# Placement of the skip term (Ds times the convolved input) within the four-direction scan of layer 0

A Trainium2 kernel in Tile, reviewed for correctness before it was run.

## The reference

~~~python
import numpy as np
import jax
import jax.numpy as jnp
def _softmax(x, axis=-1):
    return jax.nn.softmax(x, axis=axis)
def _gelu(x):
    return jax.nn.gelu(x, approximate=True)
def _silu(x):
    return jax.nn.silu(x)
def _sigmoid(x):
    return jax.nn.sigmoid(x)
def _layernorm(x, axis=-1, eps=1e-5):
    m = jnp.mean(x, axis=axis, keepdims=True)
    v = jnp.var(x, axis=axis, keepdims=True)
    return (x - m) / jnp.sqrt(v + eps)
def _scatter_add(tgt, idx, src, axis=0):
    return tgt.at[idx].add(src)
def _segment_sum(src, seg, n):
    return jax.ops.segment_sum(src, seg, n)
kernel_name = 'mk_conv_attn_hybrid_d2_conv_nhwc128_221a8e'
def setup_inputs(seed: int = 0):
    np.random.seed(seed)
    _w = jnp.asarray
    def _rec_inputs():
        import jax
        import jax.numpy as jnp
        _gk = jax.random.key(seed)
        x = -0.0009438 + 1 * jax.random.normal(jax.random.fold_in(_gk, 1), (4, 48, 48, 128), jnp.float32)
        return x
    x = _rec_inputs()
    def _L0_conv_setup():
        import jax, jax.numpy as jnp
        import numpy as np
        from jax import lax
        B, H, W, C = (4, 48, 48, 128)
        D_INNER, D_STATE, DT_RANK, K = (256, 16, 8, 4)
        key = jax.random.key(seed)
        ks = jax.random.split(key, 8)
        d, N, R = (D_INNER, D_STATE, DT_RANK)
        f32 = jnp.float32
        return {'x': jax.random.normal(ks[0], (B, H, W, C), f32), 'in_proj_w': jax.random.normal(ks[1], (2 * d, C), f32) * C ** (-0.5), 'conv_w': jax.random.normal(ks[2], (d, 1, 3, 3), f32) / 3.0, 'conv_b': jnp.zeros((d,), f32), 'x_proj_w': jax.random.normal(ks[3], (K, R + 2 * N, d), f32) * d ** (-0.5), 'dt_proj_w': jax.random.normal(ks[4], (K, d, R), f32) * R ** (-0.5), 'dt_proj_b': jax.random.uniform(ks[5], (K, d), f32, -4.0, -2.0), 'A_logs': jnp.broadcast_to(jnp.log(jnp.arange(1, N + 1, dtype=f32)), (K * d, N)).copy(), 'Ds': jnp.ones((K * d,), f32), 'norm_g': jnp.ones((d,), f32), 'norm_b': jnp.zeros((d,), f32), 'out_proj_w': jax.random.normal(ks[6], (C, d), f32) * d ** (-0.5)}
    _L0_conv_all = _L0_conv_setup()
    _L0_conv_in = {k: v for k, v in _L0_conv_all.items() if k in ('in_proj_w', 'conv_w', 'conv_b', 'x_proj_w', 'dt_proj_w', 'dt_proj_b', 'A_logs', 'Ds', 'norm_g', 'norm_b', 'out_proj_w', )}
    del _L0_conv_all
    def _L1_attn_setup():
        import jax, jax.numpy as jnp
        import numpy as np
        TEMPERATURE = 1.0
        key = jax.random.key(seed)
        x = jax.random.normal(key, (4, 4096, 128), dtype=jnp.float32)
        return {'x': x}
    _L1_attn_all = _L1_attn_setup()
    _L1_attn_in = {k: v for k, v in _L1_attn_all.items() if k in ()}
    del _L1_attn_all
    def _L1_ffn_setup():
        import jax, jax.numpy as jnp
        import numpy as np
        PADDED_SL = 8192
        TEMPERATURE = 1.0
        SIGMA_POW = 0.25
        def _stu_conv(phi, u, n):
            b, sl, d = u.shape
            sgn = jnp.where(jnp.arange(sl) % 2 == 0, 1.0, -1.0).astype(u.dtype)
            sgn3 = sgn[None, :, None]
            Vf = jnp.fft.rfft(phi, n=n, axis=0)
            Uf_p = jnp.fft.rfft(u, n=n, axis=1)
            Uf_m = jnp.fft.rfft(u * sgn3, n=n, axis=1)
            U_plus = jnp.fft.irfft(Vf[None, :, :, None] * Uf_p[:, :, None, :], n=n, axis=1)[:, :sl]
            U_minus = jnp.fft.irfft(Vf[None, :, :, None] * Uf_m[:, :, None, :], n=n, axis=1)[:, :sl]
            U_minus = U_minus * sgn[None, :, None, None]
            return (U_plus, U_minus)
        def _compute_spectral(u, sigma, phi, Mpp, Mpm):
            U_plus, U_minus = _stu_conv(phi, u, PADDED_SL)
            s = sigma ** SIGMA_POW
            out = jnp.einsum('btkd,k,kde->bte', U_plus, s, Mpp)
            out = out + jnp.einsum('btkd,k,kde->bte', U_minus, s, Mpm)
            return out
        def _compute_ar_u(Mu, u):
            sl = u.shape[1]
            out = jnp.zeros(u.shape[:2] + (Mu.shape[-1],), dtype=u.dtype)
            for i in range(Mu.shape[0]):
                ui = jnp.pad(u, ((0, 0), (i, 0), (0, 0)))[:, :sl]
                out = out + jnp.einsum('btd,de->bte', ui, Mu[i])
            return out
        def _stu(u, sigma, phi, Mu, Mpp, Mpm):
            return _compute_spectral(u, sigma, phi, Mpp, Mpm) + _compute_ar_u(Mu, u)
        key = jax.random.key(seed)
        ks = jax.random.split(key, 8)
        b, sl, d, K, k_u = (2, 4096, 128, 16, 3)
        x = jax.random.normal(ks[0], (b, sl, d), dtype=jnp.float32)
        sigma = jax.random.uniform(ks[1], (K,), dtype=jnp.float32, minval=0.001, maxval=1.0)
        phi = jax.random.normal(ks[2], (sl, K), dtype=jnp.float32) / np.sqrt(sl)
        M_u = jax.random.normal(ks[3], (4, k_u, d, d), dtype=jnp.float32) * 0.02
        M_phi_plus = jax.random.normal(ks[4], (4, K, d, d), dtype=jnp.float32) * 0.02
        M_phi_minus = jax.random.normal(ks[5], (4, K, d, d), dtype=jnp.float32) * 0.02
        log_weights = jnp.ones((4,), dtype=jnp.float32)
        u01 = jax.random.uniform(ks[6], (4,), dtype=jnp.float32, minval=1e-06, maxval=1.0 - 1e-06)
        gumbel = -jnp.log(-jnp.log(u01))
        return {'x': x, 'sigma': sigma, 'phi': phi, 'M_u': M_u, 'M_phi_plus': M_phi_plus, 'M_phi_minus': M_phi_minus, 'log_weights': log_weights, 'gumbel': gumbel}
    _L1_ffn_all = _L1_ffn_setup()
    _L1_ffn_in = {k: v for k, v in _L1_ffn_all.items() if k in ('sigma', 'phi', 'M_u', 'M_phi_plus', 'M_phi_minus', 'log_weights', 'gumbel', )}
    del _L1_ffn_all
    return {
        "x": x,
        "L0_conv_in_proj_w": _L0_conv_in["in_proj_w"],
        "L0_conv_conv_w": _L0_conv_in["conv_w"],
        "L0_conv_conv_b": _L0_conv_in["conv_b"],
        "L0_conv_x_proj_w": _L0_conv_in["x_proj_w"],
        "L0_conv_dt_proj_w": _L0_conv_in["dt_proj_w"],
        "L0_conv_dt_proj_b": _L0_conv_in["dt_proj_b"],
        "L0_conv_A_logs": _L0_conv_in["A_logs"],
        "L0_conv_Ds": _L0_conv_in["Ds"],
        "L0_conv_norm_g": _L0_conv_in["norm_g"],
        "L0_conv_norm_b": _L0_conv_in["norm_b"],
        "L0_conv_out_proj_w": _L0_conv_in["out_proj_w"],
        "L1_ffn_sigma": _L1_ffn_in["sigma"],
        "L1_ffn_phi": _L1_ffn_in["phi"],
        "L1_ffn_M_u": _L1_ffn_in["M_u"],
        "L1_ffn_M_phi_plus": _L1_ffn_in["M_phi_plus"],
        "L1_ffn_M_phi_minus": _L1_ffn_in["M_phi_minus"],
        "L1_ffn_log_weights": _L1_ffn_in["log_weights"],
        "L1_ffn_gumbel": _L1_ffn_in["gumbel"],
    }
def reference(x, L0_conv_in_proj_w, L0_conv_conv_w, L0_conv_conv_b, L0_conv_x_proj_w, L0_conv_dt_proj_w, L0_conv_dt_proj_b, L0_conv_A_logs, L0_conv_Ds, L0_conv_norm_g, L0_conv_norm_b, L0_conv_out_proj_w, L1_ffn_sigma, L1_ffn_phi, L1_ffn_M_u, L1_ffn_M_phi_plus, L1_ffn_M_phi_minus, L1_ffn_log_weights, L1_ffn_gumbel):
    import jax
    import jax.numpy as jnp
    def _L0_conv_ref(x, in_proj_w, conv_w, conv_b, x_proj_w, dt_proj_w, dt_proj_b, A_logs, Ds, norm_g, norm_b, out_proj_w):
        import jax, jax.numpy as jnp
        import numpy as np
        from jax import lax
        B, H, W, C = (4, 48, 48, 128)
        D_INNER, D_STATE, DT_RANK, K = (256, 16, 8, 4)
        B, H, W, C = x.shape
        d = in_proj_w.shape[0] // 2
        K = x_proj_w.shape[0]
        N = A_logs.shape[1]
        R = x_proj_w.shape[1] - 2 * N
        L = H * W
        xz = jnp.einsum('bhwc,ec->bhwe', x, in_proj_w)
        xin, z = jnp.split(xz, 2, axis=-1)
        xc = jnp.transpose(xin, (0, 3, 1, 2))
        xc = lax.conv_general_dilated(xc, conv_w, (1, 1), [(1, 1), (1, 1)], feature_group_count=d, dimension_numbers=('NCHW', 'OIHW', 'NCHW'))
        xc = jax.nn.silu(xc + conv_b[None, :, None, None])
        x0 = xc.reshape(B, d, L)
        x1 = jnp.transpose(xc, (0, 1, 3, 2)).reshape(B, d, L)
        xs = jnp.stack([x0, x1, x0[..., ::-1], x1[..., ::-1]], axis=1)
        x_dbl = jnp.einsum('bkdl,kcd->bkcl', xs, x_proj_w)
        dts_r, Bs, Cs = (x_dbl[:, :, :R], x_dbl[:, :, R:R + N], x_dbl[:, :, R + N:])
        dts = jnp.einsum('bkrl,kdr->bkdl', dts_r, dt_proj_w)
        dt = jax.nn.softplus(dts + dt_proj_b[None, :, :, None])
        A = -jnp.exp(A_logs).reshape(K, d, N)
        dt_t = jnp.moveaxis(dt, -1, 0)
        u_t = jnp.moveaxis(xs, -1, 0)
        B_t = jnp.moveaxis(Bs, -1, 0)
        C_t = jnp.moveaxis(Cs, -1, 0)
        def step(h, inp):
            dt_l, u_l, B_l, C_l = inp
            dA = jnp.exp(dt_l[..., None] * A)
            h = h * dA + (dt_l * u_l)[..., None] * B_l[:, :, None, :]
            y = jnp.einsum('bkdn,bkn->bkd', h, C_l)
            return (h, y)
        h0 = jnp.zeros((B, K, d, N), x.dtype)
        _, ys = lax.scan(step, h0, (dt_t, u_t, B_t, C_t))
        ys = jnp.moveaxis(ys, 0, -1)
        ys = ys + Ds.reshape(1, K, d, 1) * xs
        y = ys[:, 0] + ys[:, 2][..., ::-1]
        y1 = ys[:, 1] + ys[:, 3][..., ::-1]
        y = y + jnp.transpose(y1.reshape(B, d, W, H), (0, 1, 3, 2)).reshape(B, d, L)
        y = jnp.transpose(y, (0, 2, 1))
        mu = jnp.mean(y, -1, keepdims=True)
        var = jnp.var(y, -1, keepdims=True)
        y = (y - mu) * lax.rsqrt(var + 1e-05) * norm_g + norm_b
        y = y.reshape(B, H, W, d) * jax.nn.silu(z)
        return jnp.einsum('bhwd,cd->bhwc', y, out_proj_w)
    def _L1_attn_ref(x):
        import jax, jax.numpy as jnp
        import numpy as np
        TEMPERATURE = 1.0
        attn = jnp.einsum('bnd,bmd->bnm', x / TEMPERATURE, x)
        attn = jax.nn.softmax(attn, axis=-1)
        out = jnp.einsum('bnm,bmd->bnd', attn, x)
        return out
    def _L1_ffn_ref(x, sigma, phi, M_u, M_phi_plus, M_phi_minus, log_weights, gumbel):
        import jax, jax.numpy as jnp
        import numpy as np
        PADDED_SL = 8192
        TEMPERATURE = 1.0
        SIGMA_POW = 0.25
        def _stu_conv(phi, u, n):
            b, sl, d = u.shape
            sgn = jnp.where(jnp.arange(sl) % 2 == 0, 1.0, -1.0).astype(u.dtype)
            sgn3 = sgn[None, :, None]
            Vf = jnp.fft.rfft(phi, n=n, axis=0)
            Uf_p = jnp.fft.rfft(u, n=n, axis=1)
            Uf_m = jnp.fft.rfft(u * sgn3, n=n, axis=1)
            U_plus = jnp.fft.irfft(Vf[None, :, :, None] * Uf_p[:, :, None, :], n=n, axis=1)[:, :sl]
            U_minus = jnp.fft.irfft(Vf[None, :, :, None] * Uf_m[:, :, None, :], n=n, axis=1)[:, :sl]
            U_minus = U_minus * sgn[None, :, None, None]
            return (U_plus, U_minus)
        def _compute_spectral(u, sigma, phi, Mpp, Mpm):
            U_plus, U_minus = _stu_conv(phi, u, PADDED_SL)
            s = sigma ** SIGMA_POW
            out = jnp.einsum('btkd,k,kde->bte', U_plus, s, Mpp)
            out = out + jnp.einsum('btkd,k,kde->bte', U_minus, s, Mpm)
            return out
        def _compute_ar_u(Mu, u):
            sl = u.shape[1]
            out = jnp.zeros(u.shape[:2] + (Mu.shape[-1],), dtype=u.dtype)
            for i in range(Mu.shape[0]):
                ui = jnp.pad(u, ((0, 0), (i, 0), (0, 0)))[:, :sl]
                out = out + jnp.einsum('btd,de->bte', ui, Mu[i])
            return out
        def _stu(u, sigma, phi, Mu, Mpp, Mpm):
            return _compute_spectral(u, sigma, phi, Mpp, Mpm) + _compute_ar_u(Mu, u)
        T = x.shape[1]
        outs = []
        for i, frac in enumerate((1, 2, 4, 8)):
            xi = x[:, :T // frac]
            si = _stu(xi, sigma, phi, M_u[i], M_phi_plus[i], M_phi_minus[i])
            si = jnp.pad(si, ((0, 0), (0, T - si.shape[1]), (0, 0)))
            outs.append(si)
        y_soft = jax.nn.softmax((log_weights + gumbel) / TEMPERATURE)
        y_hard = jax.nn.one_hot(jnp.argmax(y_soft), 4, dtype=y_soft.dtype)
        weights = y_hard - jax.lax.stop_gradient(y_soft) + y_soft
        stacked = jnp.stack(outs, axis=-1)
        return jnp.sum(stacked * weights, axis=-1)
    def _gn(v, G=32, eps=1e-5):
        B_, H_, W_, C_ = v.shape
        g = v.reshape(B_, H_, W_, G, C_ // G)
        m = jnp.mean(g, axis=(1, 2, 4), keepdims=True)
        s = jnp.var(g, axis=(1, 2, 4), keepdims=True)
        return ((g - m) / jnp.sqrt(s + eps)).reshape(v.shape)
    def _ln_c(v, eps=1e-6):
        m = jnp.mean(v, axis=-1, keepdims=True)
        s = jnp.var(v, axis=-1, keepdims=True)
        return (v - m) / jnp.sqrt(s + eps)
    def _ln_t(v, eps=1e-5):
        m = jnp.mean(v, axis=-1, keepdims=True)
        s = jnp.var(v, axis=-1, keepdims=True)
        return (v - m) / jnp.sqrt(s + eps)
    def _to_tokens(v):
        B_, H_, W_, C_ = v.shape
        return v.reshape(B_, H_ * W_, C_)
    def _from_tokens(t, like):
        return t.reshape(like.shape)
    x = x + _L0_conv_ref(_gn(x), L0_conv_in_proj_w, L0_conv_conv_w, L0_conv_conv_b, L0_conv_x_proj_w, L0_conv_dt_proj_w, L0_conv_dt_proj_b, L0_conv_A_logs, L0_conv_Ds, L0_conv_norm_g, L0_conv_norm_b, L0_conv_out_proj_w)
    t = _to_tokens(x)
    t = t + _L1_attn_ref(_ln_t(t))
    t = t + _L1_ffn_ref(_ln_t(t), L1_ffn_sigma, L1_ffn_phi, L1_ffn_M_u, L1_ffn_M_phi_plus, L1_ffn_M_phi_minus, L1_ffn_log_weights, L1_ffn_gumbel)
    x = _from_tokens(t, x)
    return x
~~~

## The kernel before

This version deadlocked:

~~~text
DeadlockException: Deadlock detected!
Tile yr1_0_0_0_27193 (needed by I-27195, InstDMACopy from kernel.py::291) is waiting for a slot of tag 'yr' of pool 'l0' (bufs=4); all of that tag's slots are held by yr1_0_1_0_26252, yr1_0_1_1_26253, yr1_2_1_0_26256, yr1_2_1_1_26257.
Tile xr1_0_27413 (needed by I-27414, InstDMACopy from kernel.py::297) is waiting for a slot of tag 'xe' of pool 'l0' (bufs=1); all of that tag's slots are held by xr1_1_26839.
Tile xw2_31_26778 (needed by I-26779, InstDMACopy from kernel.py::143) is waiting for a slot of tag 'xt' of pool 'l0' (bufs=2); all of that tag's slots are held by xw2_15_26556, xw2_23_26679.
Tile tt0_14_0_30861 (needed by I-30863, InstDMACopy from kernel.py::744) is waiting for a slot of tag 'tt' of pool 'st' (bufs=4); all of that tag's slots are held by tt0_12_0_28892, tt0_12_1_28893, tt0_13_0_28898, tt0_13_1_28899.
Tile G0_14_30859 (needed by I-30860, InstDMACopy from kernel.py::740) is waiting for a slot of tag 'G' of pool 'st' (bufs=2); all of that tag's slots are held by G0_12_28890, G0_13_28896.
Tile xc2_0_26176 (needed by I-26437, InstTensorTensor from kernel.py::211) is waiting for a slot of tag 'xc0' of pool 'l0' (bufs=1); all of that tag's slots are held by xc1_0_12654.
Tile xc2_1_26177 (needed by I-26456, InstTensorTensor from kernel.py::211) is waiting for a slot of tag 'xc1' of pool 'l0' (bufs=1); all of that tag's slots are held by xc1_1_12655.
[cut]
~~~

Parts that the change does not touch are left out, as marked.

~~~python
from collections import deque
from contextlib import ExitStack
import concourse.bass as bass
import concourse.tile as tile
from concourse import mybir
from concourse.masks import make_identity
from concourse._compat import with_exitstack
F32 = mybir.dt.float32
AF = mybir.ActivationFunctionType
ALU = mybir.AluOpType
AX = mybir.AxisListType
PSUM = bass.MemoryType.PSUM
DRAM = bass.MemoryType.DRAM
P = 128
B, H, W, C = 4, 48, 48, 128
L = H * W
NJ = L // 256
NT = L // P
D, NS, R, K = 256, 16, 8, 4
NH = D // P
CH = 384
NC = L // CH
NB = CH // P
RW = CH // W
KF = 16
NF = 4
LA = L // 2
SEGS = [(0, 144, 3), (144, 288, 2), (288, 576, 1), (576, 1152, 0)]
LN_EXP_SET = 6
SHIFT = -64.0
RATE = 0.7
NCB = 5
NEAR = 2 * CH + 1
FAR = 2 * NCB * (P + 1)
TT = FAR + CH + 1
SB = 10
HEAD_PE = {n for n in range(NS) if n % 8 not in (0, 3, 6)}
HEAD_C = {(n, 1) for n in range(NS) if n % 8 != 7}
BODY_C = set()
PAIRS = [set(), set(), {0, 2, 4, 6}, {0, 2, 4, 6}]
FAST = {(3, k) for k in range(0, KF, 2)} | {(2, k) for k in range(10, KF, 2)}
AHEAD = 6
TAPS_PE = 2
ZSTEP = 16
YBACK = 10
PREP = 2
NBC = 5
LAG = 7
@with_exitstack
def hybrid_kernel(ctx: ExitStack, tc: tile.TileContext, a: dict, out: bass.AP):
    nc = tc.nc
    const = ctx.enter_context(tc.tile_pool(name="const", bufs=1))
    l0 = ctx.enter_context(tc.tile_pool(name="l0", bufs=1))
    st = ctx.enter_context(tc.tile_pool(name="st", bufs=1))
    dram = ctx.enter_context(tc.tile_pool(name="dram", bufs=1, space=DRAM))
    psum = ctx.enter_context(tc.tile_pool(name="psum", bufs=1, space=PSUM))
    nc.scalar.add_instruction(mybir.InstLoadActFuncSet(
        name=nc.get_next_instruction_name(), act_func_set_id=LN_EXP_SET))
    def bank(name):
        return psum.tile([P, 512], F32, tag="as", name=name, bufs=3)
    def scratch(name):
        return psum.tile([P, 512], F32, tag="da", name=name, bufs=3)
    ident = const.tile([P, P], F32, name="ident")
    make_identity(nc, ident)
    mhalf = const.tile([P, NT], F32, name="mhalf")
    nc.vector.memset(mhalf, -0.5)
    shift = const.tile([P, 1], F32, name="shift")
# ... lines 68 to 71 left out
    def load(name, shape, src):
        t = const.tile(shape, F32, name=name)
# ... lines 74 to 80 left out
    A = load("A", [P, K, NH, NS], a["A_logs"].rearrange("(k h p) n -> p k h n", p=P, h=NH))
# ... lines 82 to 87 left out
    dsum = const.tile([P, NH], F32, name="dsum")
# ... lines 89 to 91 left out
    skip = const.tile([P, NH, P], F32, name="skip")
    for h in range(NH):
        nc.vector.tensor_scalar_mul(skip[:, h], ident, dsum[:, h:h + 1])
    ones = const.tile([P, 1], F32, name="ones")
    nc.vector.tensor_add(ones, ident[:, R:R + 1], ident[:, 64 + R:65 + R])
    gmean = const.tile([P, C // 4, 4], F32, name="gmean")
# ... lines 98 to 103 left out
    carry = const.tile([P, NH, NS], F32, name="carry")
    xpad = [const.tile([P, RW + 2, W + 2], F32, name=f"xpad{i}") for i in range(2)]
    for t in xpad:
        nc.vector.memset(t, 0.0)
    t_d = [dram.tile([L, C], F32, name=f"t{b}") for b in range(B)]
    comb_d = dram.tile([KF * 2, 3 * NCB, 2 * P], F32, name="comb_d")
    y_d = [dram.tile([L, D], F32, name=f"y{i}_d") for i in range(3)]
    G_d = dram.tile([KF, P, 2, NF, C], F32, name="G_d")
    Gu_d = dram.tile([P, 3, NF, C], F32, name="Gu_d")
# ... lines 113 to 119 left out
    spare = [st.tile([P, NJ, 2, C], F32, tag="xn", bufs=2, name=f"spare{q}").rearrange("p J f c -> p (J f c)")
# ... lines 121 to 124 left out
    dAs = [st.tile([P, NJ, 2, C], F32, tag="t", name="dAs0").rearrange("p J f c -> p (J f c)"),
           st.tile([P, L + 2], F32, tag="xnT", name="dAs1"), st.tile([P, L], F32, tag="acc", name="dAs2")]
# ... lines 127 to 138 left out
    def x_columns(b, lo, hi, space, name):
        n = (hi - lo) * W
        J = 3 if n == CH else 4
        xt = l0.tile([P, 4, C], F32, tag="xt", bufs=2, name=f"x{name}{b}_{lo}")[:n // J, :J]
# ... lines 143 to 147 left out
    def x_normed(b, g, *rows):
        ps = x_columns(b, *rows)
        x = l0.tile([P, (RW + 2) * W], F32, tag="xn", bufs=2, name=f"xn{rows[-1]}{b}_{rows[0]}")[:, :ps.shape[1]]
        nc.scalar.activation(x, ps, AF.Identity, scale=g[:, 3:4], bias=g[:, 4:5])
        return x
    def prologue(b):
        zs_d = dram.tile([P, NH, L], F32, tag="zs", bufs=2, name=f"zs{b}")
        xc = [l0.tile([P, H, W], F32, tag=f"xc{h}", name=f"xc{b}_{h}") for h in range(NH)]
        begun[b] = xc, zs_d
        firsts[b] = {}
        xd_d[b] = [dram.tile([P, L], F32, tag=f"xd{q}", bufs=2, name=f"xd{b}_{q}") for q in range(2)]
        stats = l0.tile([P, NC, 6], F32, tag="gst", name=f"gst{b}")
# ... lines 160 to 162 left out
        mv = l0.tile([P, 2], F32, tag="gmv", name=f"gmv{b}")
        nc.vector.bn_aggr(mv, stats)
        g = l0.tile([P, 5], F32, tag="gg", name=f"gg{b}")
# ... lines 166 to 177 left out
        if b == 0:
            dg = st.tile([P, TT], F32, tag="tt", bufs=4, name="dg")[:, :9 * P].rearrange("p (t c) -> p t c", t=9)
            for t in range(9):
                nc.scalar.mul(dg[:, t], ident, cw[:, 0, t:t + 1])
        for c in range(NC):
            for h in range(NH):
# ... lines 184 to 196 left out
                v = l0.tile([P, CH], F32, tag="w", bufs=3, name=f"v{b}_{h}_{c}")
# ... lines 198 to 208 left out
                e = l0.tile([P, CH], F32, tag="e", bufs=2, name=f"se{b}_{h}_{c}")
# ... lines 210 to 224 left out
    def gate(b, g, zs_d):
        for c in range(NC):
            x = x_normed(b, g, c * RW, (c + 1) * RW, scratch, "z")
            for h in range(NH):
                ps = scratch(f"z{b}_{h}_{c}")
                nc.tensor.matmul(ps[:, :CH], win[:, D + h * P:D + (h + 1) * P], x, start=True, stop=True)
                v = l0.tile([P, CH], F32, tag="w", bufs=3, name=f"zv{b}_{h}_{c}")
                nc.scalar.copy(v, ps[:, :CH])
                e = l0.tile([P, CH], F32, tag="e", bufs=2, name=f"ze{b}_{h}_{c}")
# ... lines 234 to 237 left out
    def x_proj(b, q, c):
# ... lines 239 to 243 left out
        xd = l0.tile([P, CH], F32, tag="yt", bufs=3, name=f"xd{b}_{q}_{c}")
# ... lines 245 to 251 left out
    def prep(b, k, c, res):
        q, r0 = k % 2, 64 * (k // 2)
        cs = slice(c * CH, (c + 1) * CH)
        xr = l0.tile([P, CH], F32, tag="xr", bufs=2, name=f"xr{b}_{k}_{c}")[r0:r0 + R + 1]
        nc.sync.dma_start(xr, xd_d[b][q][r0:r0 + R + 1, cs])
        yield
        for h in range(NH):
            ps = scratch(f"dt{b}_{k}_{c}_{h}")
            nc.tensor.matmul(ps[:, :CH], dtw[r0:r0 + R + 1, q, h * P:(h + 1) * P], xr, start=True, stop=True)
            e = l0.tile([P, CH], F32, tag="e", bufs=2, name=f"e{b}_{k}_{c}_{h}")
            nc.scalar.activation(e, ps[:, :CH], AF.Abs)
            r = l0.tile([P, CH], F32, tag="w", bufs=3, name=f"r{b}_{k}_{c}_{h}")
            nc.scalar.activation(r, ps[:, :CH], AF.Relu)
            nc.scalar.activation(e, e, AF.Exp, scale=-1.0)
            u = l0.tile([P, CH], F32, tag="u", bufs=2, name=f"u{b}_{k}_{c}_{h}")
            nc.vector.tensor_scalar_add(u, e, 1.0)
            w = l0.tile([P, CH], F32, tag="w", bufs=3, name=f"w{b}_{k}_{c}_{h}")
            nc.vector.scalar_tensor_tensor(w, u, 1.0, e, ALU.subtract, ALU.subtract)
            nc.vector.tensor_tensor(w, r, w, ALU.subtract)
            dt = l0.tile([P, CH], F32, tag=f"dt{h}", bufs=2, name=f"dt{b}_{k}_{c}_{h}")
            nc.scalar.activation(dt, u, AF.Ln)
            nc.gpsimd.tensor_tensor(dt, dt, w, ALU.add)
            du = l0.tile([P, CH], F32, tag=f"du{h}", bufs=2, name=f"du{b}_{k}_{c}_{h}")
            nc.gpsimd.tensor_tensor(as3(du), as3(dt), in_order(begun[b][0][h], k, c), ALU.mult)
            res[h] = dt, du, take(duTs) if b == 0 else None
            yield
        if b == 0:
            yield
            for h in range(NH):
                ps = scratch(f"dut{b}_{k}_{c}_{h}")
                for j in range(NB):
                    transpose(ps[:, j * P:(j + 1) * P], res[h][1][:, j * P:(j + 1) * P])
                nc.scalar.copy(res[h][2], ps[:, :CH])
                yield
    def y_rows(i, c, h):
        return y_d[i].rearrange("(j p) (h d) -> p h j d", p=P, h=NH)[:, h, c * NB:(c + 1) * NB]
    def y_back(b, i, c):
        yr = [l0.tile([P, CH], F32, tag="yr", bufs=4, name=f"yr{b}_{i}_{c}_{h}") for h in range(NH)]
        for h in range(NH):
            nc.sync.dma_start(yr[h].rearrange("p (j d) -> p j d", j=NB), y_rows(i, c, h))
        return yr
    def epilogue(b, c, y, others, zs_d):
        cs = slice(c * CH, (c + 1) * CH)
        rows = slice(c * NB, (c + 1) * NB)
        xt = l0.tile([P, NB, C], F32, tag="xe", name=f"xr{b}_{c}")
        nc.sync.dma_start(xt, a["x"][b].rearrange("(j p) c -> p j c", p=P)[:, rows])
        pl = []
        for h in range(NH):
            yl = l0.tile([P, CH], F32, tag="yt", bufs=3, name=f"yl{b}_{c}_{h}")
            nc.vector.tensor_tensor(yl, y[h][:, :CH], others[0][h], ALU.add)
            nc.gpsimd.tensor_tensor(yl, yl, others[1][h], ALU.add)
            pl.append(yl)
        yield
        mv = l0.tile([P, NB, 2], F32, tag="emv", bufs=2, name=f"emv{b}_{c}")
        for j in range(NB):
            stats = l0.tile([P, NH, 6], F32, tag="est", bufs=2, name=f"est{b}_{c}_{j}")
            for h in range(NH):
                nc.vector.bn_stats(stats[:, h], pl[h][:, j * P:(j + 1) * P])
            nc.vector.bn_aggr(mv[:, j], stats)
        rs = l0.tile([P, NB], F32, tag="ers", bufs=2, name=f"ers{b}_{c}")
        nc.vector.tensor_scalar_add(rs, mv[:, :, 1], 1e-5)
        nc.gpsimd.tensor_tensor(rs, rs, mhalf[:, :NB], ALU.pow)
        yield
        zs = [l0.tile([P, CH], F32, tag="e", bufs=2, name=f"zr{b}_{c}_{h}") for h in range(NH)]
        yg = []
        for h in range(NH):
            nc.sync.dma_start(zs[h], zs_d[:, h, cs])
            for j in range(NB):
                js = slice(j * P, (j + 1) * P)
                nc.vector.tensor_scalar(pl[h][:, js], pl[h][:, js], mv[:, j, 0:1], rs[:, j:j + 1],
                                        ALU.subtract, ALU.mult)
            ps = scratch(f"eb{b}_{c}_{h}")
            for j in range(NB):
                transpose(ps[:, j * P:(j + 1) * P], pl[h][:, j * P:(j + 1) * P])
            g = l0.tile([P, CH], F32, tag="u", bufs=2, name=f"yg{b}_{c}_{h}")
            nc.scalar.activation(g, ps[:, :CH], AF.Identity, scale=ng[:, h:h + 1], bias=nb[:, h:h + 1])
            nc.gpsimd.tensor_tensor(g, g, zs[h], ALU.mult)
            yg.append(g)
            yield
        ps = scratch(f"eo{b}_{c}")
        for j in range(NB):
            for h in range(NH):
                nc.tensor.matmul(ps[:, j * C:(j + 1) * C], yg[h][:, j * P:(j + 1) * P], ow[:, h, :],
                                 start=(h == 0), stop=(h == NH - 1))
        xf = xt.rearrange("p j c -> p (j c)")
        nc.vector.tensor_tensor(xf, xf, ps[:, :NB * C], ALU.add)
        nc.sync.dma_start(t_d[b].rearrange("(j p) c -> p j c", p=P)[:, rows], xt)
        yield
    ORDER = [(k, c) for k in (0, 1, 3, 2) for c in (range(NC) if k < 2 else reversed(range(NC)))]
    def unit(b, k, c, n, h, dt, du, duT, bB, bC, dB):
        name = f"{b}_{k}_{c}_{n}_{h}"
        rev = k >= 2
        first, last = (NC - 1, 0) if rev else (0, NC - 1)
        pool_c = on_pool(b, n, h)
        if dB is not None:
            dA = take(dAs)
            s = psum.tile([P, 512], F32, tag="as", bufs=3, name=f"s{name}")[:, :CH]
            for j in range(NB):
                js = slice(j * P, (j + 1) * P)
                nc.tensor.matmul(s[:, js], duT[:, js], dB[:, j], start=True, stop=True)
        else:
            dA = psum.tile([P, 512], F32, tag="da", bufs=3, name=f"h{name}")[:, :CH]
            s = l0.tile([P, CH], F32, tag="s", bufs=SB, name=f"s{name}")
            nc.gpsimd.tensor_tensor(s, du, bB, ALU.mult)
        nc.scalar.activation(dA, dt, AF.Exp, scale=A[:, k, h, n:n + 1])
        in_sbuf, in_psum = (dA, s) if dB is not None else (s, dA)
        hs = in_sbuf if pool_c else in_psum
        init = 0.0 if c == first else carry[:, h, n:n + 1]
        way = slice(None, None, -1 if rev else 1)
        nc.vector.tensor_tensor_scan(hs[:, way], dA[:, way], s[:, way], init, ALU.mult, ALU.add)
        end = 0 if rev else CH - 1
        if pool_c:
            if c != last:
                nc.vector.tensor_copy(carry[:, h, n:n + 1], hs[:, end:end + 1])
            nc.gpsimd.tensor_tensor(hs, hs, bC, ALU.mult)
        else:
            nc.vector.tensor_tensor(in_sbuf, hs, bC, ALU.mult)
            if c != last:
                nc.scalar.copy(carry[:, h, n:n + 1], hs[:, end:end + 1])
        return in_sbuf
    def layer0():
        side, ahead = deque(), deque()
        def step(queue):
            while queue:
                try:
                    next(queue[0])
                    return
                except StopIteration:
                    queue.popleft()
        def finish(queue):
            while queue:
                step(queue)
        waiting, ends, side_y = [], [], [None] * NH
        def add_up(keep):
            while len(waiting) > keep:
                s, y, h, start, stop, more = waiting.pop(0)
                for j in range(NB):
                    transpose(y[:, j * P:(j + 1) * P], s[:, j * P:(j + 1) * P], start and j == 0,
                              stop and j == NB - 1)
                if start and more is not None:
                    for j in range(NB):
                        nc.tensor.matmul(y[:, j * P:(j + 1) * P], more[:, j * P:(j + 1) * P], skip[:, h],
                                         start=False, stop=False)
                if stop:
                    ends.pop(0)(h)
        def end_of(b, k, c, y, others):
            def end(h):
                if k == ORDER[-1][0]:
                    side_y[h] = y[h]
                    if h == NH - 1:
                        side.append(epilogue(b, c, list(side_y), others, begun[b][1]))
                    return
                yt = l0.tile([P, CH], F32, tag="yt", bufs=3, name=f"yt{b}_{k}_{c}_{h}")
                if k < 2:
                    nc.scalar.copy(yt, y[h][:, :CH])
                    nc.sync.dma_start(y_rows(k, c, h), yt.rearrange("p (j d) -> p j d", j=NB))
                    return
                nc.vector.tensor_tensor(yt, y[h][:, :CH], others[0][h], ALU.add)
                by_column = y_d[2].rearrange("(r w) (h d) -> w r h d", w=W, h=NH)
                for i in range(RW):
                    for j in range(NB):
                        lo, hi = max(i * H, j * P), min((i + 1) * H, (j + 1) * P)
                        if lo < hi:
                            nc.sync.dma_start(by_column[c * RW + i, lo - i * H:hi - i * H, h],
                                              yt[lo - j * P:hi - j * P, j * P:(j + 1) * P])
            return end
        start0 = prologue(0)
        for _ in range(NC + 1 + AHEAD * NH):
            next(start0)
        ahead.append(start0)
        for b in range(B):
            xc = begun[b][0]
            ready = None
            for i, (k, c) in enumerate(ORDER):
                now, ready, preparing = firsts[b] if i == 0 else ready, {}, None
                q, rev = k % 2, k // 2
                y = [psum.tile([P, 512], F32, tag=f"y{h}", name=f"y{b}_{k}_{c}_{h}") for h in range(NH)]
                others = []
                ends.extend([end_of(b, k, c, y, others)] * NH)
                held = {}
                for n in range(NS):
                    if n == YBACK and k >= 2:
                        others.extend(y_back(b, x, c) for x in ((1,) if k == 3 else (0, 2)))
                    if i + 1 < len(ORDER):
                        if n == 0 and ORDER[i + 1] == (1, 0):
                            for j in range(NC):
                                x_proj(b, 1, j)
                        if n == PREP:
                            preparing = prep(b, *ORDER[i + 1], ready)
                        if n >= PREP and n % 2 == 0:
                            next(preparing, None)
                        if n == NS // 2 and i + 2 == len(ORDER) and 0 < b < B - 1:
                            ahead.append(prologue(b + 1))
                    src = xd_d[b][q].rearrange("(r s n) l -> r s n l", r=2, s=4)[rev, 2:, n, c * CH:(c + 1) * CH]
                    bB = dB = None
                    if b == 0 and n in HEAD_PE:
                        dB = st.tile([P, NB, P], F32, tag="U", bufs=5, name=f"dB{b}_{k}_{c}_{n}")
                        for j in range(NB):
                            nc.scalar.mul(dB[:, j], ident, bT[q][:, c, j, rev, n:n + 1])
                    else:
                        bB = l0.tile([P, CH], F32, tag="bB", bufs=3, name=f"bB{b}_{k}_{c}_{n}")
                        nc.sync.dma_start(bB, src[0].partition_broadcast(P))
                    bC = l0.tile([P, CH], F32, tag="bC", bufs=NBC, name=f"bC{b}_{k}_{c}_{n}")
                    nc.sync.dma_start(bC, src[1].partition_broadcast(P))
                    for h in range(NH):
                        s = unit(b, k, c, n, h, *now[h], bB, bC, dB)
                        pair = in_pairs(b, n)
                        if pair and n % 2 == 0:
                            held[h] = s
                            continue
                        if pair:
                            nc.gpsimd.tensor_tensor(held[h], held[h], s, ALU.add)
                            s = held[h]
                        more = None
                        if k == ORDER[-1][0]:
                            more = xc[h].rearrange("p h w -> p (h w)")[:, c * CH:(c + 1) * CH]
                        waiting.append((s, y[h], h, n == 0 or (pair and n == 1), n == NS - 1, more))
                        add_up(LAG)
                    step(side)
                    step(ahead)
                    if n % 2 or b == 0:
                        step(ahead)
                    if n % ZSTEP == ZSTEP - 1:
                        step(later)
                    yield 1.0 / (NS * len(ORDER))
            add_up(0)
            finish(side)
            finish(ahead)
            done[0] = b + 1
            if b == 0:
                for _ in prologue(1):
                    yield 0.002
    def weights():
        sm = lambda n, w: st.tile([P, w], F32, tag=f"w_{n}", name=n)
        lg, gu, m, hard, wts = sm("lg", NF), sm("gu", NF), sm("mx", 2), sm("hard", NF), sm("wts", NF)
        nc.sync.dma_start(lg, a["log_weights"].partition_broadcast(P))
        nc.sync.dma_start(gu, a["gumbel"].partition_broadcast(P))
        nc.vector.tensor_add(lg, lg, gu)
        nc.vector.tensor_reduce(m[:, 0:1], lg, AX.X, ALU.max)
        nc.vector.tensor_scalar(lg, lg, m[:, 0:1], None, ALU.subtract)
        nc.scalar.activation(lg, lg, AF.Exp)
        nc.vector.tensor_reduce(m[:, 0:1], lg, AX.X, ALU.add)
        nc.vector.reciprocal(m[:, 0:1], m[:, 0:1])
        nc.vector.tensor_scalar_mul(lg, lg, m[:, 0:1])
        nc.vector.tensor_reduce(m[:, 0:1], lg, AX.X, ALU.max)
        nc.vector.tensor_scalar(hard, lg, m[:, 0:1], None, ALU.is_equal)
        nc.vector.memset(m[:, 1:2], 1.0)
        for i in range(NF):
            nc.vector.tensor_tensor(hard[:, i:i + 1], hard[:, i:i + 1], m[:, 1:2], ALU.mult)
            nc.vector.tensor_tensor(m[:, 1:2], m[:, 1:2], hard[:, i:i + 1], ALU.subtract)
        nc.vector.tensor_sub(wts, hard, lg)
        nc.vector.tensor_add(wts, wts, lg)
        sg, quarter = sm("sg", KF), sm("quarter", KF)
        nc.sync.dma_start(sg, a["sigma"].partition_broadcast(P))
        nc.vector.memset(quarter, 0.25)
        nc.gpsimd.tensor_tensor(sg, sg, quarter, ALU.pow)
        ws = st.tile([P, KF, NF], F32, tag="w_ws", name="ws")
        for i in range(NF):
            nc.vector.tensor_scalar_mul(ws[:, :, i], sg, wts[:, i:i + 1])
        ph = st.tile([P, TT], F32, tag="tt", bufs=4, name="ph")[:2 * KF, :LA]
        nc.sync.dma_start(ph, a["phi"].rearrange("k q l -> (k q) l")[:, :LA])
        lag = lambda m: ph[:, LA - P * (m + 1):LA - P * (m - 1)]
        both = st.tile([P, TT], F32, tag="tt", bufs=4, name="both")[:2 * KF, :6 * 2 * P].rearrange(
            "p (j c) -> p j c", j=6)
        nc.vector.tensor_copy(both[:, 0], lag(3))
        nc.vector.tensor_tensor(both[:, 0, :P], both[:, 0, :P], ph[:, LA - P:], ALU.add)
        for i in (1, 2):
            nc.vector.tensor_tensor(both[:, i], lag(i), lag(3 + i), ALU.add)
        v, w, m = (both[:, i] for i in range(3, 6))
        stt = nc.vector.scalar_tensor_tensor
        for i in range(3):
            comb = st.tile([P, TT], F32, tag="tt", bufs=4, name=f"comb{i}")[:2 * KF, :NCB * 2 * P].rearrange(
                "p (j c) -> p j c", j=NCB)
            if i < 2:
                d = [lag(3 * i + 1 + x) for x in range(5)]
            else:
                d = [lag(1), lag(2), both[:, 0], both[:, 1], both[:, 2]]
            nc.vector.tensor_tensor(v, d[1], d[3], ALU.subtract)
            nc.vector.tensor_tensor(w, d[2], d[3], ALU.subtract)
            stt(m, v, -0.5, d[0], ALU.mult, ALU.add)
            nc.vector.tensor_tensor(comb[:, 0], m, d[2], ALU.subtract)
            stt(comb[:, 1], w, 0.5, d[1], ALU.mult, ALU.add)
            nc.vector.tensor_scalar_mul(m, v, -1.0 / 3.0)
            stt(comb[:, 2], w, 0.5, m, ALU.mult, ALU.add)
            nc.vector.tensor_scalar_mul(comb[:, 3], v, -1.0 / 6.0)
            stt(m, v, 2.0, d[4], ALU.mult, ALU.add)
            nc.vector.tensor_tensor(comb[:, 4], m, d[2], ALU.subtract)
            nc.sync.dma_start(comb_d[:, NCB * i:NCB * (i + 1)], comb)
        yield
        def mix(dst, src, w):
            nc.vector.tensor_scalar_mul(dst[:, 0], src[:, 0], w[:, 0:1])
            for i in range(1, NF):
                nc.vector.scalar_tensor_tensor(dst[:, i], src[:, i], w[:, i:i + 1], dst[:, i - 1],
                                               ALU.mult, ALU.add)
        for k in range(KF):
            mp, ms = (st.tile([P, TT], F32, tag="tt", bufs=4, name=f"{x}{k}")[:, :2 * NF * C].rearrange(
                "p (q i e) -> p q i e", q=2, i=NF) for x in ("mp", "ms"))
            nc.sync.dma_start(mp[:, 0], a["M_phi_plus"][:, k].rearrange("i d e -> d i e"))
            nc.sync.dma_start(mp[:, 1], a["M_phi_minus"][:, k].rearrange("i d e -> d i e"))
            nc.gpsimd.tensor_tensor(ms[:, 0], mp[:, 0], mp[:, 1], ALU.add)
            nc.gpsimd.tensor_tensor(ms[:, 1], mp[:, 0], mp[:, 1], ALU.subtract)
            G = st.tile([P, 2, NF, C], F32, tag="G", bufs=2, name=f"Gw{k}")
            for q in range(2):
                mix(G[:, q], ms[:, q], ws[:, k])
            nc.sync.dma_start(G_d[k], G)
            yield
        for j in range(3):
            mu = st.tile([P, TT], F32, tag="tt", bufs=4, name=f"mu{j}")[:, :NF * C].rearrange("p (i e) -> p i e", i=NF)
            nc.sync.dma_start(mu, a["M_u"][:, j].rearrange("i d e -> d i e"))
            G = st.tile([P, 2, NF, C], F32, tag="G", bufs=2, name=f"Gu{j}")
            mix(G[:, 0], mu, wts)
            nc.sync.dma_start(Gu_d[:, j], G[:, 0])
            yield
    GJ = 3
    GT = 2 * GJ
    def norm_tokens(name, src, dst, g):
        s3, d3 = (t.rearrange("p J f c -> p (J f) c")[:, g * GT:(g + 1) * GT] for t in (src, dst))
        stats = st.tile([P, GT, 6], F32, tag="ln_st", bufs=2, name=f"{name}_st{g}")
        mv = st.tile([P, GT, 2], F32, tag="ln_mv", bufs=2, name=f"{name}_mv{g}")
        rs = st.tile([P, GT], F32, tag="ln_rs", bufs=2, name=f"{name}_rs{g}")
        for i in range(GT):
            nc.vector.bn_stats(stats[:, i], s3[:, i])
            nc.vector.bn_aggr(mv[:, i], stats[:, i])
        nc.vector.tensor_scalar_add(rs, mv[:, :, 1], 1e-5)
        nc.gpsimd.tensor_tensor(rs, rs, mhalf[:, :GT], ALU.pow)
        for i in range(GT):
            nc.vector.tensor_scalar(d3[:, i], s3[:, i], mv[:, i, 0:1], rs[:, i:i + 1], ALU.subtract, ALU.mult)
    def begin1(b, g):
        if b not in norms:
            norms[b] = (st.tile([P, NJ, 2, C], F32, tag="t", name=f"t{b}"),
                        st.tile([P, NJ, 2, C], F32, tag="xn", bufs=2, name=f"xn{b}"),
                        st.tile([P, L + 2], F32, tag="xnT", name=f"xnT{b}"))
        t, xn, xnT = norms[b]
        js = slice(g * GJ, (g + 1) * GJ)
        nc.sync.dma_start(t[:, js], t_d[b].rearrange("(J p f) c -> p J f c", p=P, f=2)[:, js])
        yield
        norm_tokens(f"xn{b}", t, xn, g)
        yield
        xf = xn.rearrange("p J f c -> p (J f) c")
        for c in (2 * g, 2 * g + 1):
            ps = bank(f"xntr{b}_{c}")
            for j in range(NB):
                transpose(ps[:, j * P:(j + 1) * P], xf[:, c * NB + j])
            nc.scalar.copy(xnT[:, c * CH:(c + 1) * CH], ps[:, :CH])
        yield
    def attention(b, t, xn, xnT):
        xn, tf = (x.rearrange("p J f c -> p (J f) c") for x in (xn, t))
        sums = st.tile([P, NT, NC + 1], F32, tag="sums", name=f"sums{b}")
        oT = st.tile([P, L], F32, tag="acc", name=f"oT{b}")
        for c in range(NC):
            cs = slice(c * CH, (c + 1) * CH)
            po = bank(f"o{b}_{c}")
            held = None
            for m in range(NT + 1):
                if m < NT:
                    ps = bank(f"s{b}_{c}_{m}")
                    nc.tensor.matmul(ps[:, :CH], xnT[:, m * P:(m + 1) * P], xnT[:, cs], start=True, stop=True)
                    p = st.tile([P, CH], F32, tag="U", bufs=5, name=f"p{b}_{c}_{m}")
                    nc.scalar.activation(p, ps[:, :CH], AF.Exp, bias=shift, accum_out=sums[:, m, c:c + 1])
                if held is not None:
                    nc.tensor.matmul(po[:, :CH], xn[:, m - 1], held, start=(m == 1), stop=(m == NT))
                held = p
                yield 1.28
            nc.scalar.copy(oT[:, cs], po[:, :CH])
        nc.vector.tensor_reduce(sums[:, :, NC:], sums[:, :, :NC], AX.X, ALU.add)
        nc.vector.reciprocal(sums[:, :, NC], sums[:, :, NC])
        for c in range(NC):
            ps = bank(f"otr{b}_{c}")
            for j in range(NB):
                transpose(ps[:, j * P:(j + 1) * P], oT[:, (c * NB + j) * P:(c * NB + j + 1) * P])
            for j in range(NB):
                m = c * NB + j
                nc.vector.scalar_tensor_tensor(tf[:, m], ps[:, j * P:(j + 1) * P], sums[:, m, NC:], tf[:, m],
                                               ALU.mult, ALU.add)
            yield 0.32
    def segments(lo, hi):
        return [(max(lo, x), min(hi, y), s) for x, y, s in SEGS if x < hi and y > lo]
    def taps(t, lo, hi):
        return t[:, TT - 2 - lo:TT - 2 - hi:-1] if hi < TT - 1 else t[:, TT - 2 - lo::-1]
    def comb(t, i, back):
        i *= P + 1
        return t[:, i + 127 + back:(i + back - 1 if i + back else None):-1]
    def near(ps, u, t, g, back, J0, c, start, stop):
        c0, last = c * CH, (c + 1) * NB - 1
        for J in range(J0, last + 1):
            lo = max(c0, J * P)
            nc.tensor.matmul(ps[:, lo - c0:CH], u[:, J, g, :], taps(t, lo - J * P - back, c0 + CH - J * P - back),
                             start=start and J == J0, stop=stop and J == last)
    def ends(ps, u0, u2, t, i, back, start, stop):
        nc.tensor.matmul(ps[:, :P], u2, comb(t, i, back), start=start, stop=False)
        nc.tensor.matmul(ps[:, 2 * P:CH], u0, comb(t, i + 4, back), start=False, stop=stop)
    def middles(ps, us, t, i, back, start, stop):
        for x in range(3):
            nc.tensor.matmul(ps[:, x * P:(x + 1) * P], us[:, x], comb(t, i + 1 + x, back),
                             start=start and x == 0, stop=stop and x == 2)
    def u_sums(dst, u0, u1, u2):
        nc.vector.tensor_tensor(dst[2], u0, u2, ALU.add)
        nc.vector.tensor_tensor(dst[0], dst[2], u1, ALU.add)
        nc.vector.tensor_tensor(dst[1], dst[2], u1, ALU.subtract)
        nc.vector.scalar_tensor_tensor(dst[2], u1, 2.0, u2, ALU.mult, ALU.add)
        nc.vector.scalar_tensor_tensor(dst[2], u0, 4.0, dst[2], ALU.mult, ALU.add)
    ctx_tiles, vs_tiles = [], []
    def fast_tiles(b, u):
        if not ctx_tiles:
            ring = [l0.tile([P, H, W], F32, tag=x, name=f"ring_{x}").rearrange("p h w -> p (h w)")
                    for x in ("xc0", "xc1")]
            n = NCB * (P + 1)
            ctx_tiles.extend(x[:, i * n:(i + 1) * n] for i in range(2) for x in ring)
            vs_tiles.extend(x[:, 2 * n:2 * n + 6 * C].rearrange("p (i c) -> p i c", i=6) for x in ring)
        for g in range(2):
            v = vs_tiles[g]
            nc.vector.tensor_tensor(v[:, :NB], u[:, :NB, g], u[:, NB:2 * NB, g], ALU.add)
            u_sums([v[:, 3 + i] for i in range(3)], *(v[:, i] for i in range(3)))
        return vs_tiles
    def conv_fast(name, u, us, vs, tt, ctx, g, back):
        def full(part, y, ps, whole, u0, u2, us, t, i):
# ... lines 668 to 670 left out
            m = l0.tile([P, CH], F32, tag="yr", bufs=4, name=f"m{part}{name}")
# ... lines 672 to 674 left out
            pq = l0.tile([P, CH], F32, tag="yt", bufs=3, name=f"pq{part}{name}")
# ... lines 676 to 686 left out
        y = [l0.tile([P, CH], F32, tag="bC", bufs=NBC, name=f"U{name}_0")]
        y += [l0.tile([P, CH], F32, tag="s", bufs=SB, name=f"U{name}_{c}") for c in (1, 2)]
        m = l0.tile([P, CH], F32, tag="bB", bufs=3, name=f"cm{name}")
# ... lines 690 to 701 left out
    def stu(b, t):
        u = st.tile([P, NJ, 2, C], F32, tag="xn", bufs=2, name=f"u{b}")
        uT = st.tile([P, L + 2], F32, tag="xnT", name=f"uT{b}").rearrange("p (f a) -> p f a", f=2)
# ... lines 705 to 713 left out
        acc = st.tile([P, 2, LA], F32, tag="acc", name=f"acc{b}")
        Gu = [st.tile([P, 2, NF, C], F32, tag="G", bufs=2, name=f"Gu{b}_{i}") for i in range(2)]
# ... lines 716 to 731 left out
        us = st.tile([P, 2, 2, 3, C], F32, tag="us", name=f"us{b}")
# ... lines 733 to 735 left out
        reg = st.tile([P, 2, CH], F32, tag="reg", name=f"reg{b}")
        late = []
        def load_filter(k, columns):
            G = st.tile([P, 2, NF, C], F32, tag="G", bufs=2, name=f"G{b}_{k}")
            nc.sync.dma_start(G, G_d[k])
            t = [st.tile([P, TT], F32, tag="tt", bufs=4, name=f"tt{b}_{k}_{q}") for q in range(2)]
# ... lines 742 to 769 left out
        for k0 in range(0, KF, 2):
            if (b, k0) in FAST:
                if vs is None:
                    vs = fast_tiles(b, u)
                for k in (k0, k0 + 1):
# ... lines 775 to 779 left out
                    for f in range(2):
                        U = []
# ... lines 782 to 791 left out
            for c, f in [(c, f) for c in range(2) for f in range(2)] + [(c, f) for f in range(2) for c in (2, 3)]:
# ... lines 793 to 797 left out
                for k, (G, t) in zip((k0, k0 + 1), loaded):
                    for q in range(2):
# ... lines 800 to 811 left out
                        U = st.tile([P, CH], F32, tag="U", bufs=5, name=f"U{name}")
# ... lines 813 to 829 left out
        for J in range(NJ):
# ... lines 831 to 833 left out
            o = st.tile([P, CH], F32, tag="U", bufs=5, name=f"o{b}_{J}")[:, :2 * C]
# ... lines 835 to 873 left out
def kernel(**inputs):
# ... lines 875 to 912 left out
    for n, v in lay.items():
        arrays[f"in_{n}"] = v = np.ascontiguousarray(v)
        aps[n] = nc.dram_tensor(f"in_{n}", v.shape, mybir.dt.from_np(v.dtype), kind="ExternalInput").ap()
    out = nc.dram_tensor("out_0", (B, L, C), F32, kind="ExternalOutput").ap()
# ... lines 917 to 921 left out
~~~

## The change

Layer 0 runs four scan directions per image in the order k = 0, 1, 3, 2, and adds the summed `Ds` skip once, as diagonal matmuls into the PSUM accumulator of one direction. The version adds it in the first direction of `ORDER` instead of the last. Direction 0 uses the same row-major positions as direction 2, and its result returns through `y_d[0]`, so the total is unchanged. The convolved image `xc` is then no longer needed by the final accumulators, so the next image's prologue can take over its single buffer while the current image finishes.

~~~diff
--- before.py
+++ after.py
@@ -462,9 +462,9 @@
                         if pair:
                             nc.gpsimd.tensor_tensor(held[h], held[h], s, ALU.add)
                             s = held[h]
                         more = None
-                        if k == ORDER[-1][0]:
+                        if k == ORDER[0][0]:
                             more = xc[h].rearrange("p h w -> p (h w)")[:, c * CH:(c + 1) * CH]
                         waiting.append((s, y[h], h, n == 0 or (pair and n == 1), n == NS - 1, more))
                         add_up(LAG)
                     step(side)
~~~

## The check

The check is the build for the chip, then a run in the instruction-level simulator with its race detector on. The run must end, and the outputs must be finite and agree with the reference within bounds. The ways it can end:

A. it passes
B. a data race: two accesses to the same memory (SBUF, PSUM or DRAM) that nothing orders, a PSUM bank conflict among them
C. a semaphore race: a wait that different increments can meet, or an increment or clear that is not ordered with a wait and can change what the wait sees
D. deadlock or hang: instructions wait on each other for ever, whether the build finds the cycle, the simulator stops, or the run times out
E. NaN or inf turns up in an output or on the way
F. wrong values: finite, but they differ from the reference by more than the check allows
G. a read of memory that was never written or still holds another tile's data, or an access out of bounds
H. the build refuses the kernel: no space, an operand or instruction that the hardware rules do not allow, or a check of the builder such as low-precision accumulation
I. the chip stops the program with an error

## The review, before the run

**Slot of `xc0`/`xc1` (one buffer each): the riskiest place.** In the report, `xc2_0` waits for `xc1_0`.
- `prologue(b + 1)` is queued at `n == NS // 2` of `i + 2 == len(ORDER)`, which is chunk (2,1), n = 8.
- The old skip read `xc` in every k = 2 chunk, including (2,0), which is traced after the prologue's first writes to `xc2`.
- The stalled prologue held `w`, `e` and, plausibly, `da` scratch. The units of (2,1) also need `da`. This fits the report, where the `yr1_*_1_*` tiles were never consumed.

**Readers of `xc1` after the change:**
- The skip reads it only at k = 0.
- `x_proj(b, 1, j)` reads it at n = 0 of chunk (0,5).
- `prep` reads it through `in_order(...)`. The last `prep`, for (2,0), is stepped at n = 2 (DMA), n = 4 (h = 0) and n = 6 (h = 1) of (2,1). For b > 0 the transposes behind `if b == 0` do not run.
- `gate` works from `x_normed` and does not touch `xc`.

Every visible read of `xc1` therefore precedes n = 8. The same count holds for b = 2 to 3. Image 1's prologue runs only after image 0 has ended.

**Other tags around the overlap:**
- Prologue steps: n = 8..15 gives 8 + 4 = 12 steps, then up to 24 more in (2,0). With 7 for statistics and 12 for convolutions, the convolutions end near n = 4 of (2,0). The last projection follows.
- `dt`/`du` (2 buffers): image 2's first pair reuses the slots of (2,1), whose units are all traced by then.
- `y{h}` (1 buffer): with `LAG = 7`, for b = 1, the last entry of (2,1) is popped at n = 3, h = 0 of (2,0). The first transpose into the new `y0` is traced at h = 1, just before `step(side)` traces the epilogue's read. That read does not depend on the new tile, so the scheduler can run it; there is no cycle.
- `yr` (4 buffers): epilogue (1,1) frees all four in its first step, about n = 3. `y_back` for (2,0) comes at n = 10.
- `yt` (3 buffers): `yl` holds two and the projection's `xd` uses the third briefly.
- `e` and `u`: `zs[h]` is written and used in one epilogue step. The `yg` pair is freed near n = 8.
- `gg`: `gate(1)` must finish before k = 2 because the epilogue reads `zs`, so `g1` is free.

**Values:**
- For k >= 2 the scan reverses through `[:, way]` but leaves results at natural positions. Chunk c of k = 0 and k = 2 therefore covers the same pixels.
- The matmul of `more` with diagonal `skip[:, h]` gives [position, channel], the layout of `y[h]`.
- At k = 0 the result goes through `nc.scalar.copy(yt, ...)` to `y_d[0]`. `y_back` reads it for k = 2 as `others[0]`, and the epilogue adds it once. `dsum` already sums all four directions, so the skip is neither lost nor doubled.

**PSUM accumulation:** the skip follows the opening transposes with `start=False`. Only j = 0 carries start. As the Trainium skill's "PSUM — Partial Sum Buffer" explains, that clears the bank's written bits, so the later slices overwrite and the skip then adds. For paired heads (b >= 2) the opening entry is n = 1, and `more` travels with it.

**Uninitialised reads:** `prep` for (0,c) already reads the same rows of `xc`, and it is traced before the skip of (0,c). Image 0 runs `NC + 1 + AHEAD * NH` = 19 prologue steps first, which covers all 12 convolutions. For b >= 1, `finish(ahead)` or the explicit loop completes the prologue.

**Races:** tile accesses are tracked, and the change adds no untracked buffer. The `y_d` traffic keeps its order.

**Least trusted:** the omitted prologue body, and the driver that decides when `fast_tiles` claims the `xc0`/`xc1` tags after image 3. The old build stopped before scheduling that far. The change only moves the last read of `xc3` earlier, so it cannot worsen that handover.

Chances: A 79%, B 2%, C 1%, D 12%, E 1%, F 2%, G 1%, H 2%, I 0%.

Forecast: A

## The result

The version passed the check.

## Why

The before run and this run differ in one condition, and the first deadlocked while the second passed. That settles that the placement of the skip caused the old deadlock.

**The `xc` slot, in code order.** `ORDER` ends with (2,1), (2,0), and `prologue(b + 1)` is queued in (2,1) at `n == NS // 2`, which is n = 8.
- The holder `xc1_0` was written by image 1's prologue, well before that.
- The waiter `xc2_0` gets its first write in image 2's prologue, stepped from n = 8 of (2,1) onward.
- Under `k == ORDER[-1][0]` (k = 2), the skip of chunk (2,0) read `xc1` later still.

The holder could be freed only by a read placed after the waiter. That read needed `y{h}` (one buffer), which needed chunk (2,1) to end. The report fits: `xc2_0` waits for `xc1_0`, and `xt` is held by `xw2_15` and `xw2_23`. The `yr1_0_1_*` and `yr1_2_1_*` tiles, loaded for chunk 1, were never released. `yr1_0_0_0` and `xr1_0` come later in code and look like victims.

With `k == ORDER[0][0]`, the skip reads `xc` only at k = 0. The last shown reader is then `prep` for (2,0), traced in (2,1) at n = 4 (h = 0) and n = 6 (h = 1). At n = 8 `next(preparing, None)` only ends the generator. The shown reads thus precede the waiter.

**The total.** Chunk c at k = 0 covers the same row-major pixels as at k = 2. The sum goes through `nc.scalar.copy(yt, y[h][:, :CH])` to `y_d[0]`, returns through `((1,) if k == 3 else (0, 2))`, and is added once. Choosing k = 1 or 3 would have added row-major pixels to a column-major accumulator and given wrong values (not run).

**PSUM.** The skip follows the opening transposes with `start=False`, and only `start and j == 0` opens the bank. Issuing the skip before them would have lost it in all three slices: the opening matmul overwrites slice 0 and clears the bank's written bits, so the next two transposes would overwrite as well (not run). The rule that `more` acts only when `start` is set keeps it to one addition per chunk and head, the paired ones included.

**The `y{h}` handover.** The first write to the new `y0` is traced at n = 3, h = 1 of (2,0), just before the epilogue's read of the old one. That read does not need the new tile. Image 0's k = 2 chunks have the same order, and the before run got past them, since its report shows image 1's `yr` tiles in place.

**What is not settled.** The report is cut, so the full ring is not printed. Scratch of tag `da`, shared by the units and apparently by the prologue, is a likely link from the stalled prologue to chunk (2,1). How image 0's `G0_14` and `tt0_14_0` waits join is not shown either. Most of the prologue body and the driver are left out, so their slot counts rest on the pass alone.

## On a chip

The comparison with the reference was made in the simulator, so the margin on a chip is open; "ScalarE: Activation LUTs" of the Trainium skill reports exp measured off by up to 165 ULP on [1, 2) and computed off by up to 187 ULP over [-10, 10], and exp is in every scan step. No chip run is shown.

## The review in hindsight

The forecast was right. The deciding step was listing the readers of `xc1` and placing the last one, `prep` for (2,0) at n = 6 of (2,1), before the prologue is queued at n = 8. That is the ordering the old version lacked. The check that k = 0 and k = 2 cover the same pixels, and that `others[0]` brings `y_d[0]` back once, closed the values.

Two steps were firmer than their support. "The stalled prologue held `w`, `e`" was stated as fact, while the printed report shows it holding only `xt` slots; the rest is cut.

"`gate(1)` must finish before k = 2 because the epilogue reads `zs`" takes what correctness requires as proof that it happens. The call that queues `gate` is left out, so only the pass supports it. Neither step changed the outcome, and the 12% kept for a deadlock was reasonable with the prologue body unseen.

## What to carry to other kernels

When the next iteration's producer is queued inside the current iteration and shares a one-buffer tag, list every reader of the old tile and check that the last one stands before the new tile's first write in code. One later read can deadlock the build when it depends on work that the stalled producer holds up, as the before run shows. When such a read is moved to another pass whose results are summed, check that both passes index the same positions and that the partial sum is collected exactly once.
